# A change to a kernel

A Trainium2 kernel in raw Bass. Each change is traced through the code before it is run; then its result is given, and at the end why.

## The inputs

From the reference program:

~~~python
kernel_name = 'mk_seq_preln_d2_jaxref_r8_3d6d4e'
~~~

The reference program's inputs, by name, type and shape:

~~~text
L0_attn_x: float32 [1, 2048, 128]
L0_attn_w_qkv: float32 [384, 128]
L0_attn_w_proj: float32 [128, 128]
L0_attn_q_norm_w: float32 [8]
L0_attn_k_norm_w: float32 [8]
L0_ffn_w_freq_real: float32 [128, 128]
L0_ffn_w_freq_imag: float32 [128, 128]
L0_ffn_bias: float32 [128]
L1_attn_Wq: float32 [128, 128]
L1_attn_bq: float32 [128]
L1_attn_Wk: float32 [128, 128]
L1_attn_bk: float32 [128]
L1_attn_Wv: float32 [128, 128]
L1_attn_bv: float32 [128]
L1_attn_Wo: float32 [128, 128]
L1_attn_bo: float32 [128]
L1_attn_stdp: float32 [16]
L1_ffn_Wq: float32 [128, 2560]
L1_ffn_Wkv: float32 [128, 5120]
L1_ffn_Ws: float32 [128, 40]
L1_ffn_Wd: float32 [128, 40]
L1_ffn_Wo: float32 [64, 640]
~~~

## The kernel

This version passes the check below. Parts that the changes do not touch are left out, as marked.

~~~python
from contextlib import ExitStack
import numpy as np
import concourse.bass as bass
from concourse import mybir
F32 = mybir.dt.float32
F32R = mybir.dt.float32r
BF16 = mybir.dt.bfloat16
ALU = mybir.AluOpType
ACT = mybir.ActivationFunctionType
AX = mybir.AxisListType
P = 128
T = 2048
NT = T // P
D = 128
CH = 512
NC = T // CH
TPC = CH // P
H0, D0 = 16, 8
GH = 4
NG = H0 // GH
H1, E1, D1 = 8, 5, 64
TOP = 3
LN_EPS = 1e-5
RMS_EPS = 1e-6
NEG = -1e30
NP0, NP1 = 6, 5
NS = 2
NR = 2
LOW = -3e38
M1 = NT // 2
U1 = NC * M1
ACC = 6
# ... lines 33 to 39 left out
KEEP = {"proj": 30, "keys": 40, "pj": 28, "mix": 20, "lin": 14, "norm2": 8, "norm3": 6, "gates": 16, "end": 18}
# ... lines 41 to 96 left out
        start, step = u - U1 + first, (last - first) / NT
# ... lines 98 to 125 left out
def paced(preparation, units):
    places = {("q2", 0, c): MAX0[c] for c in range(NC)}
    places |= {("q2", g, NC - 1): units * g + MAX0[-1] for g in range(1, NG)}
    at, knots, costs = 0.0, [(0.0, -30.0)], []
    for step, cost in preparation:
        if step in places:
            knots.append((at, places[step]))
        costs.append(at)
        at += cost
    return [(float(np.interp(a, *zip(*knots))), step) for a, (step, _) in zip(costs, preparation)]
def merge(preparation, units, foreground):
    seq, i = [], 0
    for u in range(2 * units):
        while i < len(preparation) and preparation[i][0] < u / 2:
            seq.append(preparation[i][1])
            i += 1
        seq += foreground(u // 2, u % 2)
    assert i == len(preparation)
    return seq
K_BY_DVE = {(g, c): 2 * (g - 1) + c + 1 for g in range(1, NG) for c in range(2)}
class Ring:
    def __init__(self, banks, seq, by_dve, by_act):
        self.banks = banks
        self.turn, self.read, self.by_act, self.order = {}, {}, by_act, []
        counts = {True: 0, False: 0}
        for step in seq:
            if step[0] in by_dve + by_act:
                a = step[0] in by_act
                counts[a] += 1
                self.turn[step], self.read[step] = len(self.order), counts[a]
                self.order.append(step)
    def bank(self, step):
        return self.banks[self.turn[step] % len(self.banks)]
def build(nc, A):
    ctx = ExitStack()
    with ctx:
        def sem(name):
            return ctx.enter_context(nc.semaphore(name))
        def sbuf(stack, name, shape, dt=F32):
            return stack.enter_context(nc.sbuf_tensor(name, shape, dt))
        ps = ctx.enter_context(nc.psum_tensor("ps", [P, 8, CH], F32))
# ... lines 167 to 170 left out
        meanvar = sbuf(ctx, "meanvar", [P, NT, 2])
        std = sbuf(ctx, "std", [P, NT])
        rstd = sbuf(ctx, "rstd", [P, NT])
        power = sbuf(ctx, "power", [P, TPC])
# ... lines 175 to 219 left out
        xn = s0("xn", [P, NT, D])
# ... lines 221 to 223 left out
        aT = sbuf(linear, "aT", [P, T])
# ... lines 225 to 244 left out
        gate = s1("gate", [P, NT, 2, H1, E1])
        topk = s1("topk", [P, NT, 2, H1, E1], BF16)
# ... lines 247 to 255 left out
        h_qk = s1("h_qk", [P, 2, NT, D1])
        h_v = s1("h_v", [P, 2, NT, D1])
        pbuf1 = s1("pbuf1", [P, NP1, 2, CH])
        den = s1("den", [P, 2, 2, CH])
        on = s1("on", [P, TPC, D1])
        onm = s1("onm", [P, TPC, E1, D1])
        rd1 = s1("rd1", [P, TPC])
        mxp1 = s1("mxp1", [P, TPC, NC // 2])
        mx1 = s1("mx1", [P, TPC])
        sk1 = s1("sk1", [P, TPC, P])
        sk2 = s1("sk2", [P, TPC, D1])
        sq1 = s1("sq1", [P, TPC, P])
        operands = lambda i: [s1(f"{name}{i}", [P, T], F32R) for name in ("k1T", "q1T", "q2T", "k2T")]
        sets = [operands(0)]
        ranking = ExitStack()
        sr = lambda name, shape, dt=F32: sbuf(ranking, name, shape, dt)
        beats = {r: sr(f"beats{r}", [P, NT * 2, H1, E1 - r]) for r in range(1, E1)}
        rank = sr("rank", [P, NT * 2, H1, E1])
        ranking.close()
        sets.append(operands(1))
        k1T, q1T, q2T, k2T = zip(*sets)
        l1.close()
        s_x = [sem(f"s_x{c}") for c in range(NC)]
        s_ident = sem("s_ident")
        s_sqr = sem("s_sqr")
        s_msr = sem("s_msr")
        s_kdve = sem("s_kdve")
        s_wqkv = sem("s_wqkv")
        s_load = sem("s_load")
        s_load1 = sem("s_load1")
        s_w = sem("s_w")
        s_row1 = sem("s_row1")
        s_out = sem("s_out")
        s_const = sem("s_const")
        s_pconst = sem("s_pconst")
        s_dve = sem("s_dve")
        s_pool = sem("s_pool")
        s_mv = sem("s_mv")
        s_std = sem("s_std")
        s_rstd = sem("s_rstd")
        s_xn = sem("s_xn")
        s_tp = sem("s_tp")
# ... lines 298 to 307 left out
        s_read0d = sem("s_read0d")
        s_read0a = sem("s_read0a")
        s_turn1 = sem("s_turn1")
        s_read1d = sem("s_read1d")
        s_read1a = sem("s_read1a")
        s_m = sem("s_m")
        s_sc = sem("s_sc")
        s_exp = sem("s_exp")
        s_av = sem("s_av")
        s_oT = sem("s_oT")
        s_pj = sem("s_pj")
        s_res = sem("s_res")
        s_gaddv = sem("s_gaddv")
        s_b0 = sem("s_b0")
        s_bo = sem("s_bo")
        s_xl = sem("s_xl")
        s_sig = sem("s_sig")
        s_rank = sem("s_rank")
        s_lin = sem("s_lin")
        s_lind = sem("s_lind")
        s_lina = sem("s_lina")
        s_at = sem("s_at")
        s_aT = sem("s_aT")
        s_lq = sem("s_lq")
        s_g1 = sem("s_g1")
        s_g2 = sem("s_g2")
        s_whi = sem("s_whi")
        s_wh = sem("s_wh")
        s_gadd = sem("s_gadd")
        s_hik = sem("s_hik")
        s_hiq = sem("s_hiq")
        s_stk = sem("s_stk")
        s_stq = sem("s_stq")
        s_kd = sem("s_kd")
        s_m1 = sem("s_m1")
        s_sc1 = sem("s_sc1")
        s_exp1 = sem("s_exp1")
# ... lines 345 to 352 left out
        LAST0 = [TPC * (c + 1) * (c + 2) // 2 for c in range(NC)]
        def foreground0(u, half):
            if half == 0:
                return [("S", u)] if u < 2 * N0 * NG else []
# ... lines 357 to 365 left out
            return seq
        def foreground1(u, half):
            seq = [("S", 2 * u + half)] if u < U1 * H1 else []
            if half == 0:
# ... lines 370 to 405 left out
        NORM = {step: i for i, step in enumerate(
# ... lines 407 to 411 left out
        ring1 = Ring(RING1, SEQ1, ("proj", "max", "F", "den", "y"), ("t", "dif", "q2", "zt"))
        PAIR1 = [step[1:] for step in SEQ1 if step[0] == "dif"]
        assert PAIR1 == [step[1:] for step in SEQ1 if step[0] == "max"]
        SLOT1 = {pair: i for i, pair in enumerate(PAIR1)}
        def wait_read(eng, ring, step):
            a, d = (s_read0a, s_read0d) if ring is ring0 else (s_read1a, s_read1d)
            eng.wait_ge(a if step[0] in ring.by_act else d, ring.read[step])
        def wait_turn(eng, ring, step):
            eng.wait_ge(s_turn0 if ring is ring0 else s_turn1, ring.turn[step] + 1)
        def place(c, part):
            return 3 * c + (part if c < NC - 1 else (part - 1) % 3)
        def diag(c, jt):
            return max(0, P * (jt - TPC * c))
        SUMS_DVE, SUMS_POOL = [], {}
        for step in SEQ1:
            if step[0] == "proj":
                _, h, n, j = step
                apart = h == 0 and (j == 1 or j == 0 and n < TPC)
                if apart and n % 2 == 0:
                    SUMS_DVE.append(step)
                elif apart or j == 2:
                    SUMS_POOL[step] = len(SUMS_POOL) + 1
        def wait_experts(eng, step):
            _, h, n, j = step
            if step in SUMS_DVE:
                eng.wait_ge(s_gaddv, SUMS_DVE.index(step) + 1)
            else:
                eng.wait_ge(s_gadd, SUMS_POOL[step if step in SUMS_POOL else ("proj", h, n, 2)])
        def wait_chunk_experts(eng, h, c, j):
            for n in (TPC * c + 2, TPC * c + 3):
                if n % 2 or ("proj", h, n, j) in SUMS_DVE:
                    wait_experts(eng, ("proj", h, n, j))
        def ranks(eng, order_after, hs, tiles):
            pairs = slice(2 * tiles.start, 2 * tiles.stop)
            rk = rank[:, pairs, hs, :]
            for r in range(1, E1):
                lo, hi = slice(0, E1 - r), slice(r, E1)
                b = beats[r][:, pairs, hs, :]
                order_after(eng.tensor_tensor(rk[:, :, :, lo], rk[:, :, :, lo], b, ALU.add))
                order_after(eng.tensor_tensor(rk[:, :, :, hi], rk[:, :, :, hi], b, ALU.subtract))
            return eng.tensor_scalar(topk[:].rearrange("p n a h e -> p (n a) h e")[:, pairs, hs, :], rk, TOP - 0.5, None,
                                     ALU.is_lt)
        first, rest = slice(0, GH), slice(GH, H0)
        halves = [slice(NT // 2 * k, NT // 2 * (k + 1)) for k in range(2)]
        def heads(i, hs, tiles):
            n = hs.stop - hs.start
            hh = slice(H0 * i + hs.start, H0 * i + hs.stop)
            t = tiles.stop - tiles.start
            a = qkv[:, tiles, 0:2 * D].rearrange("p n (h d) -> p n h d", d=D0)[:, :, hh, :]
            w = normw[:, i, :].unsqueeze(1).unsqueeze(1).to_broadcast([P, t, n, D0])
            cos, sin = (rope[:, tiles, r, :].unsqueeze(2).to_broadcast([P, t, n, D0 // 2]) for r in range(2))
            return a, ms[:, tiles, hh], tmp[:, tiles, hh, :], w, cos, sin
        def norm_and_rotate(eng, order_after, hs, tiles):
            half = D0 // 2
            parts = [heads(i, hs, tiles) for i in range(2)]
# ... lines 467 to 483 left out
            return ins
        def by_expert(queue, eng, mc, i):
            h, c = mc // NC, mc % NC
            if i < TPC:
                n = TPC * c + i
                eng.tensor_tensor(onm[:, i] if h else z[:, n], on[:, i, :].unsqueeze(1).to_broadcast([P, E1, D1]),
                                  topk[:, n, 0, h, :].unsqueeze(2).to_broadcast([P, E1, D1]),
                                  ALU.mult).then_inc(s_onm, 1)
            if i and h:
                n = TPC * c + i - 1
                queue.wait_ge(s_onm, TPC * mc + i)
                eng.tensor_tensor(z[:, n], z[:, n], onm[:, i - 1], ALU.add).then_inc(s_z, 1)
        block = ctx.enter_context(nc.Block())
        @block.sync
# ... lines 498 to 541 left out
        def _(pe):
            def transposes1(c):
                pe.wait_ge(s_xn, c + 1)
                for i in range(TPC):
                    mm = pe.transpose(ps[:, c, P * i:P * (i + 1)], xn[:, TPC * c + i, :], ident[:])
                mm.then_inc(s_tp, 1)
            def project(n):
                pe.wait_ge(s_xnT, n // TPC + 1)
                if n >= 4:
                    pe.wait_ge(s_qkvev, n - 3)
                pe.matmul(ps[:, 4 + n % 4, 0:3 * D], xnT[:, P * n:P * (n + 1)], wqkv[:],
                          start=True, stop=True).then_inc(s_qkv, 1)
# ... lines 554 to 562 left out
            def wait_keys(g, c):
                wait_read(pe, ring0, ("k", g, c))
                if (g, c) in K_BY_DVE:
                    pe.wait_ge(s_kdve, K_BY_DVE[g, c])
            def take(ring, step):
                turn = ring.turn[step]
                if turn >= len(ring.banks):
                    last = ring.order[turn - len(ring.banks)]
                    if last[0] == "k":
                        wait_keys(*last[1:])
                    else:
                        wait_read(pe, ring, last)
                return ring.bank(step)
            def chunk_transposes(ring, step, src, rows=P):
                b = take(ring, step)
                for i in range(TPC):
                    mm = pe.transpose(ps[0:rows, b, P * i:P * (i + 1)], src(i), ident[:])
                return mm
            def keep_clock(bank, kind):
                for _ in range(KEEP[kind]):
                    pe.transpose(ps[:, bank, 0:P], ident[:], ident[:])
            def key_values(c):
                pe.wait_ge(s_exp, 2 * N0 * NG)
                if c < NC - 1:
                    pe.wait_ge(s_lind, 3 * (c + 1))
                for n in range(TPC * c, TPC * (c + 1)):
                    if c == NC - 1 and n % 2 == 0:
                        pe.wait_ge(s_lind, place(c, 1 + n % TPC // 2) + 1)
                    mm = pe.matmul(ps[:, 0, 0:D + 2], kf[:, n, :], vf[:, n, :], start=n == 0, stop=n == NT - 1)
                return mm
            keep_clock(ACC, "proj")
            for step in SEQ0:
# ... lines 595 to 661 left out
                elif kind in ("at", "lt", "lt2"):
# ... lines 663 to 665 left out
                    else:
                        pe.wait_ge(s_xn, NC + NORM["sd" if kind == "lt" else "sd2", c] + 1)
                    chunk_transposes(ring0, step, lambda i: xn[:, TPC * c + i, :]).then_inc(s_turn0, 1)
                elif kind == "linq":
                    c = step[1]
# ... lines 671 to 719 left out
            def numerators(c):
                w = H0 * (D0 + 1)
                for i in range(TPC):
                    n = TPC * c + i
                    mm = pe.matmul(ps[:, 2 * (c % 2) + i // 2, w * (i % 2):w * (i % 2 + 1)], qfT[:, P * n:P * (n + 1)],
                                   bd[:, 0].rearrange("p h r -> p (h r)"), start=True, stop=True)
                mm.then_inc(s_lin, 1)
            def output(c):
                pe.wait_ge(s_lind, items + 2 + c)
                for i in range(TPC):
                    mm = pe.transpose(ps[:, 4 + c % 2, P * i:P * (i + 1)], a_n[:, TPC * c + i, :], ident[:])
                mm.then_inc(s_at, 1)
                pe.wait_ge(s_aT, c + 1)
                if c >= 2:
                    pe.wait_ge(s_res, c - 1)
# ... lines 735 to 739 left out
            def transposes3(c):
                pe.wait_ge(s_xn, NC + NORM["sd3", c] + 1)
                for i in range(TPC):
                    mm = pe.transpose(ps[:, c, P * i:P * (i + 1)], xn[:, TPC * c + i, :], ident[:])
                mm.then_inc(s_tp, 1)
            def logits(c):
                pe.wait_ge(s_xnT, NC + c + 1)
                for i in range(TPC):
                    n = TPC * c + i
                    mm = pe.matmul(ps[:, 4 + c, 80 * i:80 * (i + 1)], xnT[:, P * n:P * (n + 1)],
                                   wgate[:, :, :].rearrange("p a f -> p (a f)"), start=True, stop=True)
                mm.then_inc(s_g1, 1)
            for c in range(NC + 1):
                if c < NC:
                    numerators(c)
                if c:
                    output(c - 1)
                if c >= 3:
                    transposes3(c - 3)
            logits(0)
            keep_clock(3, "norm2")
            transposes3(2)
            logits(1)
            keep_clock(3, "norm3")
            logits(2)
            transposes3(3)
            logits(3)
            pe.wait_ge(s_g2, NC)
            for step in SEQ1:
                kind = step[0]
                if kind == "proj":
                    _, h, n, j = step
                    bank = take(ring1, step)
                    pe.wait_ge(s_wh, 3 * h + j + 1)
                    pe.wait_ge(s_xl, n // TPC + 1)
                    o, t = ps[:, bank, 0:E1 * D1], slice(P * n, P * (n + 1))
                    pe.matmul(o, xh[:, t], wh[:, j, :], start=True, stop=False)
                    pe.matmul(o, xh[:, t], wl[:, j, :], start=False, stop=False)
                    pe.matmul(o, xl[:, t], wh[:, j, :], start=False, stop=True).then_inc(s_turn1, 1)
                elif kind == "t":
                    _, h, c, w = step
                    pe.wait_ge(s_stq if w == 2 else s_stk, NC * h + c + 1)
                    src = (sk1, sk2, sq1)[w]
                    chunk_transposes(ring1, step, lambda i: src[:, i, :], D1 if w == 1 else P).then_inc(s_turn1, 1)
# ... lines 784 to 817 left out
                elif kind == "V":
# ... lines 819 to 821 left out
                    if h == 0 and c == 0:
                        wait_experts(pe, ("proj", 0, 2 * m + 1, 2))
                    if m == 0 and h * NC + c:
                        pe.wait_ge(s_oT1, h * NC + c)
# ... lines 826 to 868 left out
        def _(act):
            msg = ms[:].rearrange("p n (a h) -> p n a h", a=2)
            def deviations(c):
                act.wait_ge(s_mv, c + 1)
                tiles = slice(TPC * c, TPC * (c + 1))
                nc.scalar.activation(std[:, tiles], meanvar[:, tiles, 1], ACT.Sqrt, bias=eps[:, 0:1]).then_inc(s_std, 1)
            def tokens1(c):
                act.wait_ge(s_tp, c + 1)
                nc.scalar.activation(xnT[:, CH * c:CH * (c + 1)], ps[:, c, :], ACT.Copy).then_inc(s_xnT, 1)
            def evict(n):
                act.wait_ge(s_qkv, n + 1)
                nc.scalar.activation(qkv[:, n, :], ps[:, 4 + n % 4, 0:3 * D], ACT.Copy).then_inc(s_qkvev, 1)
            def mean_squares(hs, tiles, count):
                act.wait_ge(s_ms, count)
                nc.scalar.activation(msg[:, tiles, :, hs], msg[:, tiles, :, hs], ACT.Sqrt, bias=eps[:, 1:2],
                                     scale=1.0 / D0).then_inc(s_rms, 1)
            deviations(0)
            deviations(1)
# ... lines 887 to 902 left out
            for step in SEQ0:
                kind = step[0]
                if kind in ("k", "q", "q2"):
# ... lines 906 to 918 left out
                    else:
                        nc.scalar.activation(qT[:, g % 2, CH * c:CH * (c + 1)], ps[:, b, :],
                                             ACT.Copy).then_inc(s_read0a, 1)
                elif kind == "S":
                    u = step[1]
# ... lines 924 to 928 left out
                    nc.scalar.activation(pbuf0[:, u % NP0, :, off:CH], ps[:, b:b + 2, off:CH], ACT.Exp,
                                         scale=float(D0) ** -0.5).then_inc(s_exp, 1)
                elif kind == "O":
                    _, g, c = step
                    m = g * NC + c
                    act.wait_ge(s_av, N0 * g + LAST0[c])
                    if m >= 2:
                        wait_turn(act, ring0, ("F", (m - 2) // NC, (m - 2) % NC))
                    nc.scalar.activation(oT[:, m % 2, :], ps[:, ACC, :], ACT.Copy).then_inc(s_oT, 1)
                elif step == ("rest", 0):
                    act.wait_ge(s_msr, 2)
                    nc.scalar.activation(msg[:, :, :, rest], msg[:, :, :, rest], ACT.Sqrt, bias=eps[:, 1:2],
                                         scale=1.0 / D0).then_inc(s_rms, 1)
                    act.wait_ge(s_load1, 16 * 15)
                    nc.scalar.activation(stdp[:, 1, :], stdp[:, 0, :], ACT.Exp, scale=-1.0).then_inc(s_lina, 1)
                elif kind == "fq":
                    wait_turn(act, ring0, step)
                    b = ring0.bank(step)
                    if step[1] == 0:
                        nc.scalar.activation(ab[:].rearrange("p a q -> p (a q)"), ps[:, b, 0:2 * P],
                                             ACT.Copy).then_inc(s_read0a, 1)
                    else:
                        nc.scalar.activation(mix[:], ps[:, b, 0:P], ACT.Copy, scale=1.0 / D).then_inc(s_read0a, 1)
                elif kind in ("at", "lt", "lt2"):
                    c = step[1]
                    wait_turn(act, ring0, step)
                    nc.scalar.activation(xnT[:, CH * c:CH * (c + 1)], ps[:, ring0.bank(step), :],
                                         ACT.Copy).then_inc(s_read0a, 1)
                elif step == ("pj", NC - 1):
                    for i in range(2):
                        ins = nc.scalar.activation(k2T[i][D1:D1 + 1, :], ones[D1:D1 + 1, :].to_broadcast([1, T]), ACT.Copy)
                    ins.then_inc(s_row1, 1)
                elif kind == "linq":
# ... lines 962 to 969 left out
                    b = ring0.bank(step)
                    nc.scalar.activation(lt[:, i % 2, 0, :], ps[:, b, :], ACT.Exp, bias=bqcol[:, 0:1]).then_inc(s_lina, 1)
                    nc.scalar.activation(lt[:, i % 2, 1, :], ps[:, b, :], ACT.Relu,
                                         bias=bqcol[:, 0:1]).then_inc(s_read0a, 1)
                elif kind == "lin" and step[1] == NC - 1:
                    _, c, part = step
# ... lines 976 to 982 left out
                elif kind == "ex":
                    _, c, part = step
                    i = place(c, part)
                    act.wait_ge(s_lq, 2 * c + part)
                    nc.scalar.activation(lt[:, i % 2, 0, 0:2 * D], lt[:, i % 2, 0, 0:2 * D],
                                         ACT.Exp).then_inc(s_lina, 1)
            def cast_weights(h):
                act.wait_ge(s_w, 48 * (h + 1))
                for j in range(3):
                    if h:
                        wait_turn(act, ring1, ("proj", h - 1, NT - 1, j))
                    nc.scalar.activation(wh[:, j, :], wraw[:, j, :], ACT.Copy).then_inc(s_whi, 1)
            cast_weights(0)
            def tokens(c):
                act.wait_ge(s_tp, NC + c + 1)
                q = slice(CH * c, CH * (c + 1))
                nc.scalar.activation(xh[:, q], ps[:, c, :], ACT.Copy)
                nc.scalar.activation(xnT[:, q], ps[:, c, :], ACT.Copy).then_inc(s_xnT, 1)
            for c in range(NC + 1):
                if c < NC:
                    act.wait_ge(s_at, c + 1)
                    nc.scalar.activation(aT[:, CH * c:CH * (c + 1)], ps[:, 4 + c % 2, :], ACT.Copy).then_inc(s_aT, 1)
                if c >= 3:
                    tokens(c - 3)
            def gate_exponents(c):
                act.wait_ge(s_g1, c + 1)
                nc.scalar.activation(gate[:, TPC * c:TPC * (c + 1)].rearrange("p n a h e -> p (n a h e)"),
                                     ps[:, 4 + c, 0:80 * TPC], ACT.Exp, scale=-1.0).then_inc(s_g2, 1)
            gate_exponents(0)
            tokens(2)
            gate_exponents(1)
            gate_exponents(2)
            tokens(3)
            gate_exponents(3)
            for step in SEQ1:
                kind = step[0]
                if kind == "w":
                    cast_weights(step[1])
                elif kind == "hik":
                    _, h, c = step
                    wait_chunk_experts(act, h, c, 1)
                    if h or c:
                        wait_turn(act, ring1, ("t", h, c - 1, 1) if c else ("t", h - 1, NC - 1, 1))
                    nc.scalar.activation(sk1[:].rearrange("p n (a d) -> p n a d", a=2).bitcast(F32R),
                                         h_qk[:, 1, TPC * c:TPC * (c + 1), :].unsqueeze(2).to_broadcast([P, TPC, 2, D1]),
                                         ACT.Copy).then_inc(s_hik, 1)
                elif kind == "hiq":
                    _, h, c = step
                    wait_chunk_experts(act, h, c, 0)
                    if h or c:
                        wait_turn(act, ring1, ("t", h, c - 1, 2) if c else ("t", h - 1, NC - 1, 2))
                    nc.scalar.activation(sq1[:, :, 0:D1].bitcast(F32R), h_qk[:, 0, TPC * c:TPC * (c + 1), :],
                                         ACT.Copy).then_inc(s_hiq, 1)
                elif kind == "t":
                    _, h, c, w = step
# ... lines 1038 to 1043 left out
                    nc.scalar.activation((k1T, k2T, q1T)[w][h % 2][rows, q],
                                         ps[rows, ring1.bank(step), :], ACT.Copy).then_inc(s_read1a, 1)
                elif kind == "dif":
                    i = SLOT1[step[1:]]
# ... lines 1048 to 1052 left out
                elif kind == "q2":
                    _, h, c = step
                    wait_turn(act, ring1, step)
                    nc.scalar.activation(q2T[h % 2][D1:D1 + 1, CH * c:CH * (c + 1)],
                                         ps[D1:D1 + 1, ring1.bank(step), :], ACT.Copy).then_inc(s_read1a, 1)
                elif kind == "S":
                    s = step[1]
# ... lines 1060 to 1064 left out
                    nc.scalar.activation(pbuf1[:, u % NP1, i, :], ps[:, i, :], ACT.Exp,
                                         scale=float(D1) ** -0.5).then_inc(s_exp1, 1)
                elif kind == "O":
                    m = step[1]
                    act.wait_ge(s_av1, M1 * (m + 1))
                    if m >= 2:
                        wait_turn(act, ring1, ("F", m - 2))
                    nc.scalar.activation(oT[:, m % 2, :], ps[:, ACC, :], ACT.Copy).then_inc(s_oT1, 1)
                elif kind == "zt":
                    n = step[1]
# ... lines 1075 to 1078 left out
                    nc.scalar.activation(zT[:, n % 2, 0:2, :].rearrange("p a t -> p (a t)"), ps[:, b, 0:2 * P],
                                         ACT.Copy)
                    nc.scalar.activation(zT[0:64, n % 2, 2, :], ps[0:64, b, 2 * P:3 * P], ACT.Copy).then_inc(s_read1a, 1)
        @block.vector
        def _(dve):
            v = nc.vector
            order = [0]
            def link(ins):
                order[0] += 1
                ins.then_inc(s_dve, 1)
                dve.wait_ge(s_dve, order[0])
            def statistics(first, count):
                for n in range(first, first + count):
                    ins = v.bn_stats(stats[:, n, :], x[:, n, :])
                link(ins)
                for n in range(first, first + count):
                    ins = v.bn_aggr(meanvar[:, n, :], stats[:, n, :])
                ins.then_inc(s_mv, 1)
            def norm(first, count):
                for n in range(first, first + count):
                    ins = v.tensor_scalar(xn[:, n, :], x[:, n, :], meanvar[:, n, 0:1], rstd[:, n:n + 1],
                                          ALU.subtract, ALU.mult)
                    if n % TPC == TPC - 1:
                        ins.then_inc(s_xn, 1)
            v.memset(eps[:, 0:1], LN_EPS)
            v.memset(eps[:, 1:2], RMS_EPS)
            v.memset(ones[:], 1.0)
            def centred(c):
                tiles = slice(TPC * c, TPC * (c + 1))
                dve.wait_ge(s_std, c + 1)
                link(v.reciprocal(rstd[:, tiles], std[:, tiles]))
                norm(TPC * c, TPC)
# ... lines 1111 to 1121 left out
            v.tensor_copy(maskb[:, CH - P:CH], masks[:, 0, :])
            v.tensor_scalar(ndft[:], dft[:, 1, :], -1.0, None, ALU.mult).then_inc(s_const, 1)
            def squares(hs, tiles):
                for i in range(2):
                    a, _, t, _, _, _ = heads(i, hs, tiles)
                    ins = v.tensor_tensor(t, a, a, ALU.mult)
                link(ins)
                for i in range(2):
                    _, m, t, _, _, _ = heads(i, hs, tiles)
                    ins = v.tensor_reduce(m, t, AX.X, ALU.add)
                ins.then_inc(s_ms, 1)
            def roots(hs, tiles, count):
                dve.wait_ge(s_rms, count)
                for i in range(2):
                    m = heads(i, hs, tiles)[1]
                    ins = v.reciprocal(m, m)
                return ins
            def stage_keys(g, tiles):
                gk = qkv[:, tiles, D + 32 * g:D + 32 * (g + 1)].rearrange("p n (h d) -> p n h d", d=D0)
                v.tensor_copy(stagek[:, tiles, :, D0:2 * D0].bitcast(F32R), gk)
                link(v.tensor_copy(stagek[:, tiles, :, 0:D0].bitcast(F32R), gk))
                v.tensor_tensor(stagek[:, tiles, :, 2 * D0:3 * D0], gk, stagek[:, tiles, :, 0:D0],
                                ALU.subtract).then_inc(s_stagek, 1)
            def stage_queries(g, tiles):
                gq = qkv[:, tiles, 32 * g:32 * (g + 1)].rearrange("p n (h d) -> p n h d", d=D0)
                v.tensor_copy(stageq[:, tiles, :, 2 * D0:3 * D0].bitcast(F32R), gq)
                v.tensor_copy(stageq[:, tiles, :, 0:D0].bitcast(F32R), gq)
                link(v.memset(stageq[:, tiles, :, 24:25], 0.0))
                v.tensor_tensor(stageq[:, tiles, :, D0:2 * D0], gq, stageq[:, tiles, :, 0:D0],
                                ALU.subtract).then_inc(s_stageq, 1)
# ... lines 1152 to 1159 left out
            for step in SEQ0:
# ... lines 1161 to 1179 left out
                elif step == ("rest", 1):
                    roots(rest, slice(0, NT), 3).then_inc(s_ms, 1)
                elif kind == "max":
                    _, g, c, i, b, h, n = step
# ... lines 1184 to 1189 left out
                    else:
                        v.tensor_reduce(mxp[:, i, h:h + n, b], sc.rearrange("p (h k) -> p h k", h=n),
                                        AX.X, ALU.max).then_inc(s_read0d, 1)
                    last = step
                elif kind == "m":
# ... lines 1195 to 1199 left out
                    v.tensor_scalar(stageq[:, TPC * c:TPC * (c + 1), :, 24:25].bitcast(F32R), mx[:].unsqueeze(3),
                                    -1.0, None, ALU.mult).then_inc(s_m, 1)
                elif kind == "F":
                    _, g, c = step
# ... lines 1204 to 1209 left out
                    v.tensor_tensor(dst, o[:, :, :, 0:D0], rden[:].unsqueeze(3).to_broadcast([P, TPC, GH, D0]),
                                    ALU.mult).then_inc(s_read0d, 1)
                elif kind in ("pj", "mix"):
                    c = step[1]
# ... lines 1214 to 1221 left out
                elif kind in ("ln", "ln2"):
                    c = step[1]
                    wait_read(dve, ring0, ("at" if kind == "ln" else "lt", c))
                    dve.wait_ge(s_rstd, NORM["sd" + kind[2:], c] + 1)
                    norm(TPC * c, TPC)
                elif kind == "lin":
# ... lines 1228 to 1249 left out
                    link(v.tensor_scalar(z0, z1, 0.0, None, ALU.min))
                    v.tensor_scalar(z1, z1, 0.0, None, ALU.max).then_inc(s_lq, 1)
                elif kind == "el":
                    _, c, part = step
# ... lines 1254 to 1276 left out
            v.tensor_scalar(bd[:, 0, :, D0], blockm[:].rearrange("p (h d) -> p h d", d=D0)[:, :, 0],
                            ps[:, 0, D:D + 1], None, ALU.mult).then_inc(s_lind, 1)
            dve.wait_ge(s_lind, items + 1)
            def quotients(c):
                dve.wait_ge(s_lin, 2 + c)
                ld = lden[:, c % 2].rearrange("p (b n) h -> p b (n h)", b=2)
                o = ps[:, 2 * (c % 2):2 * (c % 2) + 2, 0:2 * H0 * (D0 + 1)].rearrange("p b (m r) -> p b m r", r=D0 + 1)
                link(v.tensor_scalar(ld, o[:, :, :, D0], 1e-6, None, ALU.add))
                link(v.reciprocal(ld, ld))
                v.tensor_tensor(a_n[:, TPC * c:TPC * (c + 1), :].rearrange("p (b n) (h d) -> p b (n h) d", b=2, d=D0),
                                o[:, :, :, 0:D0], ld.unsqueeze(3).to_broadcast([P, 2, 2 * H0, D0]),
                                ALU.mult).then_inc(s_lind, 1)
            def residual(c):
                dve.wait_ge(s_pj, c + 1)
                dve.wait_ge(s_bo, c + 1)
                xc = x[:, TPC * c:TPC * (c + 1), :]
                ins = v.tensor_tensor(xc, ps[:, 6 + c % 2, :].rearrange("p (n d) -> p n d", n=TPC), xc, ALU.add)
                ins.then_inc(s_res, 1)
                dve.wait_ge(s_res, c + 1)
                statistics(TPC * c, TPC)
            for c in range(NC + 1):
                if c < NC:
                    quotients(c)
                if c:
                    residual(c - 1)
                if c >= 2:
                    dve.wait_ge(s_rstd, NORM["sd3", c - 2] + 1)
                    norm(TPC * (c - 2), TPC)
            dve.wait_ge(s_rstd, NORM["sd3", NC - 1] + 1)
            norm(TPC * (NC - 1), TPC)
            def gates(h, tiles):
                cols = gate[:, tiles, :, h, :]
                link(v.reciprocal(cols, cols))
                link(v.tensor_tensor(cols, cols, topk[:, tiles, :, h, :], ALU.mult))
            def sum_experts(step):
                _, h, n, j = step
                wait_read(dve, ring1, step)
                v.tensor_reduce(h_qk[:, j, n, :], gt[:, n % 2, j].rearrange("p e d -> p d e"), AX.X,
                                ALU.add).then_inc(s_gaddv, 1)
            def beaten(hs, tiles):
                link(v.tensor_scalar(gate[:, tiles, :, hs, :], gate[:, tiles, :, hs, :], 1.0, None, ALU.add))
                pairs = slice(2 * tiles.start, 2 * tiles.stop)
                g = gate[:].rearrange("p n a h e -> p (n a) h e")[:, pairs, hs, :]
                for r in range(1, E1):
                    ins = v.tensor_tensor(beats[r][:, pairs, hs, :], g[:, :, :, r:E1], g[:, :, :, 0:E1 - r], ALU.is_lt)
                return ins
            dve.wait_ge(s_pconst, 3)
            for half in range(2):
                tiles = slice(NT // 2 * half, NT // 2 * (half + 1))
                dve.wait_ge(s_g2, NC // 2 * (half + 1))
                link(beaten(slice(0, 1), tiles))
                link(ranks(v, link, slice(0, 1), tiles))
                gates(0, tiles)
            unsummed = None
            for step in SEQ1:
                kind = step[0]
                if kind == "beats":
                    beaten(slice(1, H1), slice(0, NT)).then_inc(s_sig, 1)
                elif kind == "ranks":
                    dve.wait_ge(s_sig, 1)
                    ranks(v, link, slice(*step[1:]), slice(0, NT)).then_inc(s_rank, 1)
                elif kind == "gate":
                    dve.wait_ge(s_rank, 1 if step[1] < 4 else 2)
                    gates(step[1], slice(0, NT))
                elif kind == "proj":
                    _, h, n, j = step
                    wait_turn(dve, ring1, step)
                    if h or n >= 2:
                        wait_experts(dve, ("proj", h if n >= 2 else h - 1, n - 2 if n >= 2 else NT - 2 + n, j))
                    v.tensor_tensor(gt[:, n % 2, j], ps[:, ring1.bank(step), 0:E1 * D1].rearrange(
                        "p (e d) -> p e d", e=E1), gate[:, n, min(j, 1), h, :].unsqueeze(2).to_broadcast([P, E1, D1]),
                        ALU.mult).then_inc(s_read1d, 1)
                    if unsummed:
                        sum_experts(unsummed)
# ... lines 1351 to 1369 left out
                elif kind == "m":
# ... lines 1371 to 1379 left out
                    v.tensor_scalar(sq2[:, :, D1:D1 + 1], mx1[:].unsqueeze(2), -1.0, None,
                                    ALU.mult).then_inc(s_m1, 1)
                elif kind == "D":
                    u = step[1]
# ... lines 1384 to 1394 left out
                elif kind == "F":
# ... lines 1396 to 1400 left out
                    o = ps[:, ring1.bank(step), :].rearrange("p (n a d) -> p n d a", n=TPC, a=2)
                    v.tensor_reduce(on[:], o, AX.X, ALU.add).then_inc(s_read1d, 1)
                elif kind == "den":
                    m = step[1]
# ... lines 1405 to 1407 left out
                    v.tensor_tensor(on[:], on[:], rd1[:].unsqueeze(2).to_broadcast([P, TPC, D1]),
                                    ALU.mult).then_inc(s_read1d, 1)
                    if m == NC * H1 - 1:
                        wait_read(dve, ring1, step)
# ... lines 1412 to 1420 left out
        def _(pool):
            g_ = nc.gpsimd
            order = [0]
            def link(ins):
                order[0] += 1
                ins.then_inc(s_pool, 1)
                pool.wait_ge(s_pool, order[0])
            g_.memset(stageq[:, :, :, 24:32], 0.0)
            g_.memset(stagek[:, :, :, 24:25], 1.0)
            g_.memset(stagek[:, :, :, 25:32], 0.0)
            g_.memset(stagev[:, :, :, :, D0:D0 + 1].rearrange("p b n h r -> p (b n h) r"), 1.0)
            g_.memset(stagev[:, :, :, :, D0 + 1:32].rearrange("p b n h r -> p (b n h) r"), 0.0)
            g_.memset(power[:], -0.5)
            g_.memset(kM0[:].bitcast(F32), 0.0).then_inc(s_pconst, 1)
            pool.wait_ge(s_pconst, 1)
            pool.wait_ge(s_qkvev, NT)
            def deviation(step):
                tiles = slice(TPC * step[1], TPC * (step[1] + 1))
                pool.wait_ge(s_mv, NC + 1 + NORM[step])
                link(g_.tensor_scalar(rstd[:, tiles], meanvar[:, tiles, 1], LN_EPS, None, ALU.add))
                g_.tensor_tensor(rstd[:, tiles], rstd[:, tiles], power[:], ALU.pow).then_inc(s_rstd, 1)
            for i in range(2):
                _, m, t, _, _, _ = heads(i, rest, slice(0, NT))
                pool.wait_ge(s_sqr, i + 1)
                link(g_.tensor_tensor(t[:, :, :, 0:4], t[:, :, :, 0:4], t[:, :, :, 4:8], ALU.add))
                link(g_.tensor_tensor(t[:, :, :, 0:2], t[:, :, :, 0:2], t[:, :, :, 2:4], ALU.add))
                g_.tensor_tensor(m.unsqueeze(3), t[:, :, :, 0:1], t[:, :, :, 1:2], ALU.add).then_inc(s_msr, 1)
            for step in SEQ0:
                if step == ("rest", 1):
                    pool.wait_ge(s_ms, 3)
                    norm_and_rotate(g_, link, rest, slice(0, NT)).then_inc(s_roped, 1)
                    pool.wait_ge(s_roped, 1)
                    g_.memset(kM1[:].bitcast(F32), 0.0).then_inc(s_pconst, 1)
                    pool.wait_ge(s_pconst, 2)
                elif step[0] == "stagek":
                    g = step[1]
                    if g >= 2:
                        pool.wait_ge(s_av, N0 * (g - 1))
                    gv = qkv[:, :, 2 * D + 32 * g:2 * D + 32 * (g + 1)].rearrange("p n (h d) -> p n h d", d=D0)
                    g_.tensor_copy(stagev[:, g % 2, :, :, 0:D0], gv).then_inc(s_stagev, 1)
                    pool.wait_ge(s_stagev, g + 1)
                elif step == ("F", NG - 1, NC - 1):
                    pool.wait_ge(s_sc, 2 * N0 * NG)
                    g_.memset(sq2[:].bitcast(F32), 0.0)
                    for e in range(E1):
                        ins = g_.memset(rank[:, :, :, e:e + 1], float(e))
                    ins.then_inc(s_pconst, 1)
                    pool.wait_ge(s_pconst, 3)
                elif step[0] in ("sd", "sd2"):
                    deviation(step)
                elif step[0] in ("lt", "lt2"):
                    c = step[1]
                    pool.wait_ge(s_xn, NC + NORM["sd" if step[0] == "lt" else "sd2", c] + 1)
                    if step[0] == "lt2":
                        pool.wait_ge(s_load1, 16 * 15)
                    bias, done = (bias0[:], s_b0) if step[0] == "lt" else (blin[:, 2, :], s_bo)
                    xc = x[:, TPC * c:TPC * (c + 1), :]
                    g_.tensor_tensor(xc, xc, bias.unsqueeze(1).to_broadcast([P, TPC, D]), ALU.add).then_inc(done, 1)
            def split_weights(h):
                for j in range(3):
                    pool.wait_ge(s_whi, 3 * h + j + 1)
                    g_.tensor_tensor(wl[:, j, :], wraw[:, j, :], wh[:, j, :].bitcast(F32),
                                     ALU.subtract).then_inc(s_wh, 1)
            split_weights(0)
            for c in range(NC):
                deviation(("sd3", c))
            pool.wait_ge(s_xn, NC + NORM["sd3", NC - 1] + 1)
            for c in range(NC):
                pool.wait_ge(s_xnT, NC + c + 1)
                q = slice(CH * c, CH * (c + 1))
                g_.tensor_tensor(xl[:, q], xnT[:, q], xh[:, q].bitcast(F32), ALU.subtract).then_inc(s_xl, 1)
            for step in SEQ1:
                if step[0] == "w":
                    split_weights(step[1])
                elif step in SUMS_POOL and step[3] < 2:
                    _, h, n, j = step
                    wait_read(pool, ring1, step)
                    t = gt[:, n % 2, j]
                    link(g_.tensor_tensor(gs[:, j], t[:, 0:2, :], t[:, 2:4, :], ALU.add))
                    link(g_.tensor_tensor(gsum[:, j], gs[:, j, 0, :], gs[:, j, 1, :], ALU.add))
                    g_.tensor_tensor(h_qk[:, j, n, :], gsum[:, j, :], t[:, 4, :], ALU.add).then_inc(s_gadd, 1)
                elif step in SUMS_POOL:
                    _, h, n, _j = step
                    wait_read(pool, ring1, step)
                    if h and n % TPC == 0:
                        pool.wait_ge(s_stk, NC * (h - 1) + n // TPC + 1)
                        pool.wait_ge(s_stq, NC * (h - 1) + n // TPC + 1)
                    if h >= 2 and n == 0:
                        pool.wait_ge(s_av1, U1 * (h - 1))
                    t = gt[:, n % 2]
                    if h:
# ... lines 1512 to 1522 left out
                elif step[0] == "kd":
                    _, h, p = step
                    wait_read(pool, ring1, ("t", h, 2 * p + 1, 0))
                    if h:
                        wait_turn(pool, ring1, ("dif", h - 1, NT - 1, p))
                    a, b = (k1T[h % 2][:, CH * (2 * p + i):CH * (2 * p + i + 1)].bitcast(F32) for i in range(2))
                    g_.tensor_tensor(kd[:, p, :], a, b, ALU.subtract).then_inc(s_kd, 1)
                elif step[0] == "D":
                    u = step[1]
                    mc, m = u // M1, u % M1
                    if m == M1 - 1:
                        pool.wait_ge(s_den1, u + 1)
                        dn = den[:, mc % 2, 0, :]
                        g_.tensor_tensor(dn, dn, den[:, mc % 2, 1, :], ALU.add).then_inc(s_den1s, 1)
                elif step[0] == "z":
                    _, mc, i = step
                    if i == 0:
                        wait_read(pool, ring1, ("den", mc))
                        if mc > NC:
                            pool.wait_ge(s_z, TPC * (mc - NC))
                    by_expert(pool, g_, mc, i)
_INPUTS = {
# ... lines 1545 to 1549 left out
_TRANSPOSED = {"wqkvT": "L0_attn_w_qkv", "wprojT": "L0_attn_w_proj", "lWq": "L1_attn_Wq", "lWk": "L1_attn_Wk",
# ... lines 1551 to 1564 left out
def kernel(**inputs):
# ... lines 1566 to 1574 left out
    aps = {k: nc.dram_tensor(f"in_{k}", a.shape, mybir.dt.from_np(a.dtype), kind="ExternalInput").ap()
           for k, a in arrays.items()}
    aps["out"] = nc.dram_tensor("out_0", (T, D), F32, kind="ExternalOutput").ap()
# ... lines 1578 to 1581 left out
~~~

## The check

Each version is built for the chip and then run in the instruction-level simulator with its race detector on. The run must end, and the outputs must be finite and agree with the reference within bounds. A version can fail by a data race, a semaphore race, a deadlock, NaN or inf, wrong values, a read of memory that it has not written, or a refusal by the build. The simulator fills memory that was never written with NaN and refuses most reads of bytes that still belong to an earlier tile.

## Change 1, to the kernel above

~~~diff
--- before.py
+++ after.py
@@ -271,6 +271,8 @@
         sr = lambda name, shape, dt=F32: sbuf(ranking, name, shape, dt)
         beats = {r: sr(f"beats{r}", [P, NT * 2, H1, E1 - r]) for r in range(1, E1)}
         rank = sr("rank", [P, NT * 2, H1, E1])
+        wins = sr("wins", [P, NT * 2, E1, E1 - 1])
+        lost = sr("lost", [P, NT * 2, E1])
         ranking.close()
         sets.append(operands(1))
         k1T, q1T, q2T, k2T = zip(*sets)
@@ -323,6 +325,7 @@
         s_xl = sem("s_xl")
         s_sig = sem("s_sig")
         s_rank = sem("s_rank")
+        s_beat = sem("s_beat")
         s_lin = sem("s_lin")
         s_lind = sem("s_lind")
         s_lina = sem("s_lina")
@@ -427,7 +430,7 @@
             if step[0] == "proj":
                 _, h, n, j = step
                 apart = h == 0 and (j == 1 or j == 0 and n < TPC)
-                if apart and n % 2 == 0:
+                if apart and n % 3 == 0:
                     SUMS_DVE.append(step)
                 elif apart or j == 2:
                     SUMS_POOL[step] = len(SUMS_POOL) + 1
@@ -438,9 +441,12 @@
             else:
                 eng.wait_ge(s_gadd, SUMS_POOL[step if step in SUMS_POOL else ("proj", h, n, 2)])
         def wait_chunk_experts(eng, h, c, j):
-            for n in (TPC * c + 2, TPC * c + 3):
-                if n % 2 or ("proj", h, n, j) in SUMS_DVE:
-                    wait_experts(eng, ("proj", h, n, j))
+            tiles = range(TPC * c, TPC * (c + 1))
+            by_dve = [n for n in tiles if ("proj", h, n, j) in SUMS_DVE]
+            by_pool = [n for n in tiles if n not in by_dve]
+            for own in (by_dve, by_pool):
+                if own:
+                    wait_experts(eng, ("proj", h, own[-1], j))
         def ranks(eng, order_after, hs, tiles):
             pairs = slice(2 * tiles.start, 2 * tiles.stop)
             rk = rank[:, pairs, hs, :]
@@ -760,9 +766,9 @@
             keep_clock(3, "norm2")
             transposes3(2)
             logits(1)
+            transposes3(3)
             keep_clock(3, "norm3")
             logits(2)
-            transposes3(3)
             logits(3)
             pe.wait_ge(s_g2, NC)
             for step in SEQ1:
@@ -998,21 +1004,30 @@
                 q = slice(CH * c, CH * (c + 1))
                 nc.scalar.activation(xh[:, q], ps[:, c, :], ACT.Copy)
                 nc.scalar.activation(xnT[:, q], ps[:, c, :], ACT.Copy).then_inc(s_xnT, 1)
-            for c in range(NC + 1):
-                if c < NC:
-                    act.wait_ge(s_at, c + 1)
-                    nc.scalar.activation(aT[:, CH * c:CH * (c + 1)], ps[:, 4 + c % 2, :], ACT.Copy).then_inc(s_aT, 1)
-                if c >= 3:
-                    tokens(c - 3)
+            def normed(c):
+                act.wait_ge(s_rstd, NORM["sd3", c] + 1)
+                for n in range(TPC * c, TPC * (c + 1)):
+                    ins = nc.scalar.activation(xn[:, n, :], x[:, n, :], ACT.Identity, bias=std[:, n:n + 1],
+                                               scale=rstd[:, n:n + 1])
+                ins.then_inc(s_xn, 1)
+            for c in range(NC):
+                if c >= 2:
+                    normed(c - 2)
+                act.wait_ge(s_at, c + 1)
+                nc.scalar.activation(aT[:, CH * c:CH * (c + 1)], ps[:, 4 + c % 2, :], ACT.Copy).then_inc(s_aT, 1)
+            tokens(0)
+            normed(2)
             def gate_exponents(c):
                 act.wait_ge(s_g1, c + 1)
                 nc.scalar.activation(gate[:, TPC * c:TPC * (c + 1)].rearrange("p n a h e -> p (n a h e)"),
                                      ps[:, 4 + c, 0:80 * TPC], ACT.Exp, scale=-1.0).then_inc(s_g2, 1)
+            tokens(1)
             gate_exponents(0)
+            normed(3)
+            gate_exponents(1)
             tokens(2)
-            gate_exponents(1)
+            tokens(3)
             gate_exponents(2)
-            tokens(3)
             gate_exponents(3)
             for step in SEQ1:
                 kind = step[0]
@@ -1299,11 +1314,6 @@
                     quotients(c)
                 if c:
                     residual(c - 1)
-                if c >= 2:
-                    dve.wait_ge(s_rstd, NORM["sd3", c - 2] + 1)
-                    norm(TPC * (c - 2), TPC)
-            dve.wait_ge(s_rstd, NORM["sd3", NC - 1] + 1)
-            norm(TPC * (NC - 1), TPC)
             def gates(h, tiles):
                 cols = gate[:, tiles, :, h, :]
                 link(v.reciprocal(cols, cols))
@@ -1324,8 +1334,17 @@
             for half in range(2):
                 tiles = slice(NT // 2 * half, NT // 2 * (half + 1))
                 dve.wait_ge(s_g2, NC // 2 * (half + 1))
-                link(beaten(slice(0, 1), tiles))
-                link(ranks(v, link, slice(0, 1), tiles))
+                pairs = slice(2 * tiles.start, 2 * tiles.stop)
+                g = gate[:].rearrange("p n a h e -> p (n a) h e")[:, pairs, 0, :]
+                link(v.tensor_scalar(gate[:, tiles, :, 0, :], gate[:, tiles, :, 0, :], 1.0, None, ALU.add))
+                for r in range(1, E1):
+                    v.tensor_tensor(wins[:, pairs, 0:E1 - r, r - 1], g[:, :, r:E1], g[:, :, 0:E1 - r], ALU.is_lt)
+                    ins = v.tensor_tensor(wins[:, pairs, r:E1, E1 - 1 - r], g[:, :, r:E1], g[:, :, 0:E1 - r], ALU.is_ge)
+                ins.then_inc(s_beat, 1)
+                dve.wait_ge(s_beat, half + 1)
+                link(v.tensor_reduce(lost[:, pairs, :], wins[:, pairs], AX.X, ALU.add))
+                link(v.tensor_scalar(topk[:].rearrange("p n a h e -> p (n a) h e")[:, pairs, 0, :], lost[:, pairs, :],
+                                     TOP - 0.5, None, ALU.is_lt))
                 gates(0, tiles)
             unsummed = None
             for step in SEQ1:
@@ -1437,8 +1456,14 @@
             def deviation(step):
                 tiles = slice(TPC * step[1], TPC * (step[1] + 1))
                 pool.wait_ge(s_mv, NC + 1 + NORM[step])
+                if step[0] == "sd3":
+                    g_.tensor_scalar(std[:, tiles], meanvar[:, tiles, 0], -1.0, None, ALU.mult)
                 link(g_.tensor_scalar(rstd[:, tiles], meanvar[:, tiles, 1], LN_EPS, None, ALU.add))
-                g_.tensor_tensor(rstd[:, tiles], rstd[:, tiles], power[:], ALU.pow).then_inc(s_rstd, 1)
+                ins = g_.tensor_tensor(rstd[:, tiles], rstd[:, tiles], power[:], ALU.pow)
+                if step[0] == "sd3":
+                    link(ins)
+                    ins = g_.tensor_tensor(std[:, tiles], std[:, tiles], rstd[:, tiles], ALU.mult)
+                ins.then_inc(s_rstd, 1)
             for i in range(2):
                 _, m, t, _, _, _ = heads(i, rest, slice(0, NT))
                 pool.wait_ge(s_sqr, i + 1)
@@ -1482,13 +1507,19 @@
                     g_.tensor_tensor(wl[:, j, :], wraw[:, j, :], wh[:, j, :].bitcast(F32),
                                      ALU.subtract).then_inc(s_wh, 1)
             split_weights(0)
-            for c in range(NC):
-                deviation(("sd3", c))
-            pool.wait_ge(s_xn, NC + NORM["sd3", NC - 1] + 1)
-            for c in range(NC):
+            def low_tokens(c):
                 pool.wait_ge(s_xnT, NC + c + 1)
                 q = slice(CH * c, CH * (c + 1))
                 g_.tensor_tensor(xl[:, q], xnT[:, q], xh[:, q].bitcast(F32), ALU.subtract).then_inc(s_xl, 1)
+            for c in range(NC):
+                deviation(("sd3", c))
+                if c == 2:
+                    low_tokens(0)
+            pool.wait_ge(s_beat, 1)
+            low_tokens(1)
+            low_tokens(2)
+            pool.wait_ge(s_beat, 2)
+            low_tokens(3)
             for step in SEQ1:
                 if step[0] == "w":
                     split_weights(step[1])
~~~

### Trace

1. The diff, hunk by hunk.
 - New SBUF tiles `wins` [P,32,5,4] and `lost` [P,32,5] on the `ranking` stack; new semaphore `s_beat`.
 - `SUMS_DVE` takes `n % 3 == 0` in place of `n % 2 == 0`; `wait_chunk_experts` waits for the last DVE-summed and last Pool-summed tile of the chunk.
 - PE: `transposes3(3)` moves ahead of `keep_clock(3, "norm3")` and `logits(2)`.
 - ACT: `normed(c)` writes `xn` from `x`, `std`, `rstd` and increments `s_xn`; tokens and gate exponents are reordered.
 - DVE: the sd3 `norm` calls go; head 0 ranking uses `wins`/`lost`.
 - Pool: `deviation` writes `std = -mean*rstd` for sd3; `low_tokens` is interleaved with deviations and `s_beat` waits.

2. Space. `beats` takes 32*8*(4+3+2+1)*4 = 10240 bytes and `rank` 5120, so the stack was 15360. `wins` adds 2560 and `lost` 640, reaching 18560. `ranking.close()` frees it and `operands(1)` takes 4*8192 = 32768 over the same place, so the peak does not grow. The early written row of `k2T[1]` starts at 24576, above 18560. Which layer-0 tiles lie below the new bytes is in lines left out.

3. `wins` coverage. For expert e, the lower form fills slots r-1 for r = 1..4-e, that is 0..3-e. The upper form fills slot 4-r for r = 1..e, that is 4-e..3. For e=0: slots 0..3 by the lower form; for e=2: 0,1 lower and 3,2 upper; for e=4: 3,2,1,0 upper. Every slot is written once before the reduce, so there is no unwritten read. The old rank was e plus wins of later ones minus b for earlier ones; e - sum(b) equals the count of `is_ge`, so `lost` is the same number. The last compare increments `s_beat`, and `dve.wait_ge(s_beat, half + 1)` precedes the reduce. VectorE is a strict FIFO, so the last completion covers the earlier compares.

4. Sums. For h=0, j=0, n<4, DVE has n=0,3 and Pool 1,2; for j=1 DVE has 0,3,6,9,12,15. Chunk 0, j=1: waits for n=3 on `s_gaddv` and n=2 on `s_gadd`, the highest of each. Chunk 1 (4..7): n=6 and n=7. Chunk 3: n=15 and n=14. For h>0 `by_dve` is empty and n=TPC*c+3 is awaited through the j=2 entry. Each producer works in step order, so the last index covers the others. The use of `unsummed` is partly in lines left out.

5. Pool `std`. `g_.tensor_scalar(std...)` has no link of its own, but the next instruction is linked and waited for. Each Q7 core is strict FIFO, and the semaphore fires when all eight are done, so `std` has landed before the product three operations later. The pow result is linked too. The final `.then_inc(s_rstd, 1)` publishes both `std` and `rstd`.

6. `normed` on ACT. It waits `s_rstd` at NORM["sd3",c]+1. That follows `s_mv`, which follows DVE's residual write of `x`, so `x` is ordered. Old readers of `xn` are the lt2 transposes, which ACT itself awaited by `wait_turn(act, ring0, step)` before its copies. Identity with scale rstd and bias -mean*rstd gives (x-mean)*rstd. All earlier `s_xn` increments come from DVE before the residuals, so the count has one meaning.

7. Could the new order block? ACT: normed(0), aT(2), normed(1), aT(3), tokens(0), normed(2), tokens(1), gate_exponents(0), normed(3), gate_exponents(1), tokens(2), tokens(3). PE: after the loop, logits(0), transposes3(2), logits(1), transposes3(3). normed(1) needs residual(1), whose output(1) needs only aT(1). Pool's low_tokens(0) needs tokens(0), then deviation(3) follows, which normed(3) needs; tokens(0) comes earlier on ACT. The `s_beat` 1 wait needs `s_g2` >= 2, from logits(1), without Pool. No cycle appears.

8. PSUM bank 3 after the PE move. `transposes3(3)` writes `ps[:, c, P * i:P * (i + 1)]` with c=3, so bank 3, columns 0..511, and its last transpose increments `s_tp` to the value `tokens(3)` awaits (NC+4). The next PE line is now `keep_clock(3, "norm3")`, which runs `pe.transpose(ps[:, bank, 0:P], ident[:], ident[:])` six times, bank 3, columns 0..127. Before the change the filler came first and the real transposes overwrote it.

9. Does anything hold the filler until ACT has read bank 3? `keep_clock` contains no wait. The first PE wait after it is in `logits(2)`, `pe.wait_ge(s_xnT, NC + c + 1)` = NC+3, which is tokens(2), and it comes after the filler. `tokens(3)` reads `ps[:, c, :]` twice, into `xh` and `xnT`, behind `act.wait_ge(s_tp, NC + c + 1)` alone; the fillers carry no increment, and `gate_exponents(1)` and tokens(2) ahead of it on ACT need no PE work after the fillers. So six PE writes and two ACT reads of bank 3, columns 0..127, partitions 0..127, are unordered in both directions.

10. Effect. The Trainium skill's PSUM page says TensorE writing while ScalarE reads the same bank and quadrant is a `PSUM_COLLISION`, unless separated by a semaphore. If the fillers land first, which is likely because ACT does tokens(2) before, token tile 12 becomes the identity in `xh`, `xnT` and `xl`, and its logits and projections go wrong. Either timing leaves the pair unordered.

11. Other banks. `keep_clock(3, "norm2")` still precedes any bank-3 data; numerators(3) in bank 3 was read before output(3) got its `s_lind`. logits(2) in bank 6 follows residual(2), since transposes3(3) already implied all residuals.

12. Weighing. The bank-3 conflict holds on every schedule and is met in the layer-1 norm phase; wrong values would be its consequence, later. The forecast is a data race reported between the fillers of `keep_clock(3, "norm3")` and the reads in `tokens(3)`.

Verdict before the run: it fails with a data race (chance of passing: 4 in 100).

### Result

The version failed with a data race.

~~~text
PsumBankConflict: PSUM bank conflict (core 0): Activation READ(ps) and the earlier PE WRITE(ps) both use PSUM bank 3, partitions 0-31, and nothing orders them: the earlier instruction is PE instruction #2856 and engine Activation is only synchronized with PE instructions through #2850.
Prior Instruction I-6619 :  PE Matmult out=[dt.float32@ps_set+1536:[[4096, 128], [1, 128]]] in=[dt.float32@ident_set:[[128, 128], [1, 128]], dt.float32@ident_set:[[128, 128], [1, 128]]] start_tensor_calc=True stop_tensor_calc=True is_transpose=True tile_size=(128, 128) tile_position=(0, 0) 
Current Instruction I-16770 : ACT Activation wait:S[s_tp]>=8 out=[dt.float32r@xh_set+1536:[[2048, 128], [1, 512]]] in=[dt.float32@ps_set+1536:[[4096, 128], [1, 512]], 0, 1, 0] func=ActivationFunctionType.Copy 
~~~

## Trying a fix

Step 9 found this fault. PE #2856 is the sixth `norm3` filler in bank 3; #2850 is the last instruction of `transposes3(3)`, covered by `s_tp` >= 8 in `tokens(3)`. The fillers need a bank already read, and bank 0 keeps the new order.

~~~diff
--- before.py
+++ after.py
@@ -768,5 +768,5 @@
             logits(1)
             transposes3(3)
-            keep_clock(3, "norm3")
+            keep_clock(0, "norm3")
             logits(2)
             logits(3)
~~~

`tokens(0)` is the last reader of bank 0, and `logits(0)` already made PE wait for `s_xnT` at NC + 1, so the fillers follow both reads. They leave bank 3 untouched. Later bank 0 data comes from PE itself, in queue order. No count or space changes. The remaining risk is a second fault behind the first: `low_tokens(0)` lost its `s_xn` wait, and the tiles under `xl` and `wins` are not printed. Chance of passing: 82 in 100.

The patched version passed the check.

The run confirms that the fillers' use of bank 3 was the only fault the check finds here, and that `low_tokens(0)` without its `s_xn` wait raises nothing; the forecast's worry about tiles under `xl` and `wins` rested on left-out lines. The patched version was not run on a chip. The patch cures the fault, adds no wait and gives up no part of the change. Putting the fillers ahead of `transposes3(3)`, where its `s_tp` increment comes after them again, is another place to mend (not run).

## Why change 1 failed

The deciding rule is on the Trainium skill's PSUM page: a TensorE write while ScalarE reads the same bank and quadrant raises `PSUM_COLLISION`, so a semaphore has to keep the two apart.

Before the change the fillers stood ahead of `transposes3(3)`, so its `s_tp` increment came after them.

A chip could be harmed too, by a collision if the accesses overlap in time, or by the identity in place of token tile 12 if the fillers land before the copies (not run).

The trace in hindsight. The forecast of the trace was right, and steps 8 and 9 decided it.

Step 7: "output(1) needs only aT(1)" is false; `output` also waits on `s_lind`, which `quotients(1)` increments. Step 7: "without Pool" is false; `gate_exponents(1)` follows `normed(3)`, which needs Pool's `deviation(("sd3", 3))`. Pool issues that before its `s_beat` wait, so there is still no cycle.

Step 10: the identity "in `xh`, `xnT` and `xl`" is false for `xl`: with both copies equal to the identity, their difference is 0. That the fillers likely land first was a guess.

Steps 2 and 4 left layer-0 placement and `unsummed` to omitted lines; the patched version, with those parts unchanged, passed, which settles them for the simulator.

To carry over. When a PE step that fills a PSUM bank is moved ahead of other PE writes, such as clock-keeping filler, check which bank and quadrants those writes touch and whether the reader released by the moved step's semaphore is ordered against them.
